# A change to a kernel

A Trainium2 kernel in raw Bass. Each change is traced through the code before it is run; then its result is given, and at the end why.

## The inputs

The reference program's inputs, by name, type and shape:

~~~text
x: float32 [16, 256, 256]
itok_B_0_6: int32 [16]
L0_cond_down_w: float32 [8, 256, 128]
L0_cond_down_b: float32 [8, 128]
L0_cond_up_w: float32 [8, 128, 256]
L0_cond_up_b: float32 [8, 256]
L0_cond_ln_g: float32 [8, 256]
L0_cond_ln_b: float32 [8, 256]
L0_ffn_gate_w: float32 [256, 8]
L0_ffn_gate_b: float32 [8]
L0_ffn_sh_w1: float32 [256, 1024]
L0_ffn_sh_b1: float32 [1024]
L0_ffn_sh_w2: float32 [1024, 256]
L0_ffn_sh_b2: float32 [256]
L0_ffn_ew1: float32 [8, 256, 1024]
L0_ffn_eb1: float32 [8, 1024]
L0_ffn_ew2: float32 [8, 1024, 256]
L0_ffn_eb2: float32 [8, 256]
~~~

## The kernel

This version passes the check below. Parts that the changes do not touch are left out, as marked.

~~~python
import itertools
from contextlib import ExitStack
import concourse.bass as bass
from concourse import mybir
F32 = mybir.dt.float32
F16 = mybir.dt.float16
I32 = mybir.dt.int32
U32 = mybir.dt.uint32
ALU = mybir.AluOpType
ACT = mybir.ActivationFunctionType
AX = mybir.AxisListType
B, S, D = 16, 256, 256
NE, I = 8, 1024
P = 128
NP = B // 2
TS = 256
NF = 2 * B * S // TS
NX = NF - 1 + NE
HS = TS // 2
CAP = B * S + TS
ROWS = NE * CAP + TS
RH = 2 * D + 8
EXPMASK = 0x7F800000
TINY = 1e-30
NOWHERE = 1 << 20
NM = NE + 4
FIRST = -7
NS = 4 * NP
def base(p):
    return 7 * p // 2 + FIRST
def at(s, o):
    return [p for p in range(NP) if s - base(p) == o]
def then(s, o):
    return [p for p in range(NP) if s - base(p) == o + (p < NP - 2)]
UNITS = [(NE, 0), (NE, 1)] + [(r, m) for r in range(NE) for m in range(2)]
NU = len(UNITS)
EARLY = 4
START = [-6, -2, 27, 27]
PACE = 6
def blocks(n):
    return 2 if n < NF else 1
def upto(n):
    return sum(blocks(k) for k in range(n))
def early(s, d):
    return [u for u in range(EARLY) if s == START[u] + d]
def late(n, c, d):
    return [u for u in range(EARLY, NU) if 4 * n + c - PACE * (u - EARLY) == d]
def adaln_moe(nc, x, xt, ids, wpack, vecs, gnb, gate_w, gate_b, w1, w2, b1, b2, out):
    ctx = ExitStack()
    with ctx:
        def sb(name, shape, dt):
            return ctx.enter_context(nc.sbuf_tensor(name, shape, dt))
        def sem(name):
            return ctx.enter_context(nc.semaphore(name))
        xs_d = nc.dram_tensor("xs_rows", (ROWS, RH // 2), I32, kind="Internal").ap()
# ... lines 56 to 72 left out
        wsel = sb("wsel", [P, 4, 3, 2], F32)
        etab = sb("etab", [1, 5 * NX + 2 * NE], I32)
        we = wreg[:, :].bitcast(F16)
        weu = we.rearrange("p (e m h n) -> p e m h n", e=NE, m=2, h=2)
        wsh = weu[:, NE - 1, :, :, :]
        def carve(first, end, *sizes):
            ends = list(itertools.accumulate(sizes, initial=first))
            assert ends[-1] <= end, (ends[-1], end)
            return [wreg[:, a:a + n] for a, n in zip(ends, sizes)]
        SLOT = [4096 * i for i in range(NE + 1)]
# ... lines 83 to 99 left out
        gwh = gwh_.bitcast(F16).rearrange("p (k n) -> p k n", k=2)
        idt = idt_[0:1, :].bitcast(I32)
        ups = ups_.rearrange("p (s d) -> p s d", s=3)
        gbs = gbs_.rearrange("p (s q d) -> p s q d", s=4, q=2)
# ... lines 104 to 109 left out
        MQ = MQ_.rearrange("p (r i q e) -> p r i q e", r=2, q=2, e=NE)
        PQ = PQ_.rearrange("p (i q e) -> p i q e", q=2, e=NE)
        pos = pos_.bitcast(I32).rearrange("p (r i q) -> p r i q", r=3, q=2)
        rw = rw_.rearrange("p (k i) -> p k i", i=4)
        xr = xr_.bitcast(F16).rearrange("p (r i n) -> p r i n", r=3, n=RH)
        acc = acc_.rearrange("p (r i d) -> p r i d", r=6, d=D)
        zpad = zpad_.bitcast(F16).rearrange("p (j n) -> p j n", j=2)
# ... lines 117 to 121 left out
        H = [ctx.enter_context(nc.psum_tensor(f"H{i}", [P, 512], F32)) for i in range(4)]
        Y = [ctx.enter_context(nc.psum_tensor(f"Y{i}", [P, 512], F32)) for i in range(2)]
        U = ctx.enter_context(nc.psum_tensor("U", [P, 512], F32))
        Z = ctx.enter_context(nc.psum_tensor("Z", [P, 512], F32))
        XS, XI, XM = sm[:, 0:1], sm[:, 1:2], sm[:, 2:3]
        HI_, TMP, WI, HB = sm[:, 3:4], sm[:, 4:5], sm[:, 5:6], sm[:, 6:7]
        XN, GM, TMP2 = sm[:, 7:8], sm[:, 8:9], sm[:, 9:10]
        small_max = sm[0:NM, 10:11]
        GS, GI, LS = sm[:, 11:12], sm[:, 14:15], sm[:, 15:16]
        M = H[3]
        LG = M[:, 0:64].rearrange("p (i n) -> p i n", i=4)
        RANK = M[:, 64:96].rearrange("p (i e) -> p i e", e=NE)
        COUNT = U[:, 0:NE]
        def bound(u):
            return (M if u < 2 else U)[:, 0:P]
        def part(u):
            return sm[:, 16 + u % 2:17 + u % 2]
        def scale_of(u):
            return sm[:, 12 + u % 2:13 + u % 2]
        def unit_dst(u):
            rank, m = UNITS[u]
            return wsh[:, m, :, :] if rank == NE else weu[:, rank, m, :, :]
        def xT16_of(p):
            return xT16[:, p % 3, :].rearrange("p (a t) -> p a t", a=4)
        def xTe_of(n):
            return xT16[:, (0, 0, 2)[n % 3], (n % 3 == 1) * 1024:(n % 3 == 1) * 1024 + 1024].rearrange("p (a t) -> p a t", a=4)
# ... lines 148 to 150 left out
        def yo_of(n):
            return (hhw, hlw)[n % 2]
        def acc_of(b):
            return acc[:, b // 2 % 6, 2 * (b % 2):2 * (b % 2) + 2, :]
        def yb_of(b):
            return yb[:, b // 2 % 2, b % 2, :]
        def bc(ap, shape):
            return ap.broadcast_to(shape)
# ... lines 159 to 163 left out
        d_tr = [sem(f"d_tr{i}") for i in range(3)]
        d_row = [sem(f"d_row{i}") for i in range(3)]
        d_out = [sem(f"d_out{i}") for i in range(6)]
        d_st = [sem(f"d_st{i}") for i in range(2)]
# ... lines 168 to 176 left out
        v_mxs, v_mxd, v_xs, v_gate, v_const, v_zpad = (sem("v_" + n) for n in ("mxs", "mxd", "xs", "gate", "const", "zpad"))
        v_y, v_rs, v_t, v_xl, v_L, v_M, v_sc, v_pos, v_meta = (sem("v_" + n) for n in ("y", "rs", "t", "xl", "L", "M", "sc", "pos", "meta"))
        v_lo, v_acc, v_scale, v_low, v_ptab, v_etab, v_ord, v_tot = (sem("v_" + n) for n in ("lo", "acc", "scale", "low", "ptab", "etab", "ord", "tot"))
        ve_lo, v_yo, v_sel = (sem("v_" + n) for n in ("elo", "yo", "sel"))
        q_set, q_ident, q_tri, q_iota = (sem("q_" + n) for n in ("set", "ident", "tri", "iota"))
        q_xb, q_xn, q_acc, q_tok, q_b2 = (sem("q_" + n) for n in ("xb", "xn", "acc", "tok", "b2"))
        q_root, v_var = sem("q_root"), sem("v_var")
        out_rows = out.rearrange("b s d -> (b s) d")
        def scattered(eng):
            for i in range(3):
                eng.wait_ge(d_row[i], 16 * 8 * len(range(i, NP, 3)))
        def stored(eng):
            for i in range(6):
                eng.wait_ge(d_out[i], 32 * len(range(i, NP, 6)))
        def stage_source(w, m, u):
            dst = stage[:, u % 2, :]
            if m == 0:
                return w.rearrange("a (k p) n -> p (a k) n", p=P), dst.rearrange("p (k n) -> p k n", k=2)
            return w.rearrange("a (k p) n -> p (a k) n", p=P), dst.rearrange("p (k n) -> p k n", k=8)
        def sync_program(sp):
            def load_x(b):
                if b >= 12:
                    sp.wait_ge(d_out[b // 2 % 6], 32)
                sp.dma_start(acc_of(b), x[b].rearrange("(j p) d -> p j d", p=P)).then_inc(d_x[b % 12], 16)
            def load_xT(b):
                if b >= 3:
                    sp.wait_ge(p_z, b - 2)
                sp.dma_start(xT[:, b % 3, :], xt[b].rearrange("p k n -> p (k n)")).then_inc(d_xT[b % 3], 16)
            def load_adapter(b):
                if b >= 3:
                    sp.wait_ge(p_up, b - 2)
                    sp.wait_ge(q_xb, b - 2)
                r = sp.value_load(idt[0:1, b:b + 1], min_val=0, max_val=NE - 1)
                sp.dma_start(wpk[:, b % 3, :], wpack[bass.ds(r, 1), :, :].rearrange("a p n -> p (a n)")).then_inc(d_wp[b % 3], 16)
                sp.dma_start(ups[:, b % 3, :], vecs[bass.ds(r, 1), 0:D].broadcast_to([P, D])).then_inc(d_up[b % 3], 16)
            def load_gb(b):
                if b >= 4:
                    sp.wait_ge(q_xn, b - 3)
                r = sp.value_load(idt[0:1, b:b + 1], min_val=0, max_val=NE - 1)
                sp.dma_start(gbs[:, b % 4, :, :].rearrange("p q d -> p (q d)"), vecs[bass.ds(r, 1), D:3 * D].broadcast_to([P, 2 * D])).then_inc(d_gb[b % 4], 16)
            def turn_rows(p):
                sp.wait_ge(v_xl, p + 1)
                if p >= 3:
                    sp.wait_ge(p_h, 8 * (p - 2))
                    sp.wait_ge(p_lg, p - 2)
                for i in range(4):
                    sp.dma_start_transpose(xT16_of(p)[:, :, i * P:(i + 1) * P], xr[:, p % 3, i, 0:2 * D]).then_inc(d_tr[p % 3], 16)
            def load_stage(u):
                rank, m = UNITS[u]
                if u == 2:
                    sp.wait_ge(v_ord, 1)
                sp.wait_ge(v_low, u - 1)
                e = sp.value_load(etab[0:1, 5 * NX + NE + rank:5 * NX + NE + rank + 1], min_val=0, max_val=NE - 1)
                src, dst = stage_source((w1, w2)[m][bass.ds(e, 1), :, :], m, u)
                sp.dma_start(dst, src).then_inc(d_st[u % 2], 16)
            def store_out(b):
                sp.wait_ge(v_acc, b + 1)
                sp.dma_start(out[b].rearrange("(j p) d -> p j d", p=P), acc_of(b)).then_inc(d_out[b // 2 % 6], 16)
            def pad(e):
                r = sp.value_load(etab[0:1, 5 * NX + e:5 * NX + e + 1], min_val=0, max_val=ROWS - TS)
                sp.dma_start(xs_d[bass.ds(r, TS), :].rearrange("(j p) n -> p j n", p=P), zpad[:, :, :].bitcast(I32)).then_inc(d_pad, 16)
            def load_rows(n):
                if n == 0:
                    scattered(sp)
                    sp.wait_ge(d_pad, 16 * (NE + 1))
                if n < 3:
                    sp.wait_ge(p_h, 8 * (NP - 1))
                    sp.wait_ge(p_lg, NP - 1)
                else:
                    sp.wait_ge(pe_h, 4 * (n - 2))
                nr = blocks(n) * P
                r = sp.value_load(etab[0:1, NX + n:NX + n + 1], min_val=0, max_val=ROWS - TS)
                sp.dma_start_transpose(xTe_of(n)[:, :, 0:nr], xs_d[bass.ds(r, nr), 0:D].bitcast(F16)).then_inc(d_xe[n % 3], 16)
                if n >= 6:
                    sp.wait_ge(d_add, 16 * upto(n - 5))
                sp.dma_start(xgm[:, n % 6, 0:blocks(n), :], xs_d[bass.ds(r, nr), D:RH // 2].bitcast(F32).rearrange("(j p) d -> p j d", p=P)).then_inc(d_me[n % 6], 16)
                if n >= 3:
                    sp.wait_ge(q_b2, upto(n - 2) + n - 2)
                e = sp.value_load(etab[0:1, n:n + 1], min_val=0, max_val=NE - 1)
                sp.dma_start(b2t[:, n % 3, :], b2[bass.ds(e, 1), :].broadcast_to([P, D])).then_inc(d_b2[n % 3], 16)
            sp.dma_start(idt[:, :], ids.rearrange("(a b) -> a b", a=1)).then_inc(d_ids, 16)
            load_xT(0)
            sp.wait_ge(d_ids, 16)
            load_adapter(0)
            load_x(0)
            load_xT(1)
            load_adapter(1)
            load_x(1)
            load_gb(0)
            load_gb(1)
            load_xT(2)
            load_adapter(2)
            load_x(2)
            load_x(3)
            for s in range(FIRST, NS):
                if s == 26:
                    load_stage(2)
                    load_stage(3)
                if s == 29:
                    sp.wait_ge(v_etab, 1)
                    for n in range(2):
                        load_rows(n)
                for p in at(s, -2):
                    if p >= 2:
                        load_x(2 * p)
                        load_x(2 * p + 1)
                    for b in range(max(3, 2 * p), 2 * p + 2):
                        load_xT(b)
                        load_adapter(b)
                for p in at(s, -1):
                    if p:
                        load_gb(2 * p)
                        load_gb(2 * p + 1)
                for p in at(s, 6):
                    turn_rows(p)
                if s >= 6 and s % 2 == 0:
                    store_out((s - 6) // 2)
                if s == 0:
                    sp.wait_ge(v_zpad, 1)
                    sp.dma_start(xs_d[NE * CAP:ROWS, :].rearrange("(j p) n -> p j n", p=P), zpad[:, :, :].bitcast(I32)).then_inc(d_pad, 16)
                    sp.dma_start(b2s[:, :], b2[NE:NE + 1, :].broadcast_to([P, D])).then_inc(d_b2s, 16)
                if s == 28:
                    sp.wait_ge(v_ptab, 1)
                    for e in range(NE):
                        pad(e)
            load_stage(EARLY)
            load_stage(EARLY + 1)
            for b in range(B - 3, B):
                store_out(b)
            for n in range(NX + 1):
                if n + 2 < NX:
                    load_rows(n + 2)
                for c in range(4):
                    for u in late(n, c, -8):
                        load_stage(u)
            sp.wait_ge(d_add, 16 * upto(NX))
        def gpsimd_program(pool):
            pool.memset(ident[:, :], 0.0).then_inc(q_set, 1)
            pool.memset(ones[:, :], 1.0).then_inc(q_set, 1)
            pool.memset(onesf[:, :], 1.0).then_inc(q_set, 1)
            pool.memset(half[:, :], -0.5).then_inc(q_set, 1)
            pool.wait_ge(q_set, 4)
            pool.affine_select(out=ident[:, :], in_=ident[:, :], compare_op=ALU.not_equal, fill=1.0, base=0,
                               pattern=[[-1, P]], channel_multiplier=1).then_inc(q_ident, 1)
            pool.affine_select(out=tri[:, :], in_=ones[:, :], compare_op=ALU.is_gt, fill=0.0, base=0,
                               pattern=[[1, P]], channel_multiplier=-1).then_inc(q_tri, 1)
            pool.iota(t3_[:, 0:NX].bitcast(I32), pattern=[[1, NX]], base=0, channel_multiplier=0).then_inc(q_iota, 1)
            def xb(b):
                pool.wait_ge(d_up[b % 3], 16 * (b // 3 + 1))
                pool.wait_ge(d_x[b % 12], 16 * (b // 12 + 1))
                if b >= 4:
                    pool.wait_ge(v_xl, b // 2 - 1)
                    pool.wait_ge(q_acc, b - 3)
                    pool.wait_ge(a_xh, b // 2 - 1)
                pool.tensor_tensor(yb_of(b).rearrange("p (j d) -> p j d", j=2), acc_of(b),
                                   bc(ups[:, b % 3, :].unsqueeze(1), [P, 2, D]), ALU.add).then_inc(q_xb, 1)
            def root(p):
                pool.wait_ge(v_var, p + 1)
                pool.tensor_tensor(rs[:, p % 2, 1, :], rs[:, p % 2, 0, :], half[:, :], ALU.pow).then_inc(q_root, 1)
            def rows(b):
                pool.wait_ge(v_t, b + 1)
                y = yb_of(b).rearrange("p (j d) -> p j d", j=2)
                pool.tensor_tensor(y, y, bc(gbs[:, b % 4, 1:2, :], [P, 2, D]), ALU.add).then_inc(q_xn, 1)
            def residual(b):
                pool.wait_ge(q_xn, b + 1)
                pool.tensor_tensor(acc_of(b), acc_of(b), yb_of(b).rearrange("p (j d) -> p j d", j=2), ALU.add).then_inc(q_acc, 1)
            def tokens(p):
                if p >= 3:
                    pool.wait_ge(d_row[p % 3], 16 * 8 * (p // 3))
                pool.iota(xr[:, p % 3, :, 2 * D + 6:RH].bitcast(I32), pattern=[[P, 4], [0, 1]], base=512 * p, channel_multiplier=1).then_inc(q_tok, 1)
            def scatter(p, i):
                pool.wait_ge(v_pos, p + 1)
                pool.wait_ge(v_meta, p + 1)
                pool.wait_ge(v_xl, p + 1)
                pool.wait_ge(q_tok, p + 1)
                for q in range(2):
                    pool.indirect_dma_start(xs_d, bass.IndirectOffsetOnAxis(pos[:, p % 3, i, q:q + 1], 0), xr[:, p % 3, i, :].bitcast(I32), None).then_inc(d_row[p % 3], 16)
            for s in range(FIRST, NS):
                for p in at(s, 3):
                    root(p)
                for p in at(s, 5):
                    rows(2 * p)
                    rows(2 * p + 1)
                for p in at(s, 0):
                    xb(2 * p)
                for p in at(s, 1):
                    xb(2 * p + 1)
                for p in at(s, 6):
                    residual(2 * p)
                    residual(2 * p + 1)
                    tokens(p)
                for p in range(NP):
                    for i in range(4):
                        if s == base(p) + (11 + i if p < NP - 2 else 10 + i // 2):
                            scatter(p, i)
            def weigh_bias(n):
                pool.wait_ge(v_sel, n + 1)
                pool.wait_ge(d_b2[n % 3], 16 * (n // 3 + 1))
                if n >= 2:
                    pool.wait_ge(v_yo, n - 1)
                for j in range(blocks(n)):
                    pool.tensor_scalar(b2w[:, n % 2, j, :], b2t[:, n % 3, :], wsel[:, n % 4, 0, j:j + 1], None, ALU.mult).then_inc(q_b2, 1)
                pool.wait_ge(q_b2, upto(n + 1) + n)
                pool.wait_ge(ae_b2, upto(n + 1))
                w = b2w[:, n % 2, 0:blocks(n), :]
                pool.tensor_tensor(w, w, b2f[:, 0:blocks(n), :], ALU.add).then_inc(q_b2, 1)
            def add_rows(n):
                pool.wait_ge(v_yo, n + 1)
                if n:
                    pool.wait_ge(d_add, 16 * upto(n))
                for j in range(blocks(n)):
                    pool.indirect_dma_start(out_rows, bass.IndirectOffsetOnAxis(xgm[:, n % 6, j, 3:4].bitcast(I32), 0), yo_of(n)[:, j, :],
                                            None, bounds_check=B * S - 1, oob_is_err=False, compute_op=ALU.add).then_inc(d_add, 16)
            weigh_bias(0)
            stored(pool)
            for n in range(1, NX):
                weigh_bias(n)
                add_rows(n - 1)
            add_rows(NX - 1)
        def scalar_program(act):
            def load_shared(m):
                src, dst = stage_source((w1, w2)[m][NE:NE + 1, :, :], m, m)
                act.dma_start(dst, src).then_inc(d_st[m], 16)
            for dst, src in ((gnb_t[:, :], gnb.rearrange("t e (a c) -> (t e a) c", c=32)),
                             (b1t[:, :, :], b1),
                             (gw[:, :, :], gate_w.rearrange("(k p) e -> p k e", p=P)),
                             (gb[:, :], gate_b.rearrange("(a e) -> a e", a=1).broadcast_to([P, NE]))):
                act.dma_start(dst, src, allow_slow_non_contiguous=True).then_inc(d_small, 16)
            load_shared(0)
            def relu(b):
                act.wait_ge(p_z, b + 1)
                if b >= 2:
                    act.wait_ge(p_up, b - 1)
                act.activation(zT[:, b % 2, :], Z[:, 0:256], ACT.Relu, bias=wpk[:, b % 3, 512:513]).then_inc(a_z, 1)
            def norm(p):
                act.wait_ge(v_rs, p + 1)
                r = rs[:, p % 2, :, :]
                for i in range(4):
                    y = yb[:, p % 2, i // 2, i % 2 * D:(i % 2 + 1) * D]
                    act.activation(y, y, ACT.Identity, bias=r[:, 5, i:i + 1], scale=r[:, 4, i:i + 1]).then_inc(a_n, 1)
            def high_rows(p):
                act.wait_ge(q_xn, 2 * p + 2)
                act.wait_ge(v_xs, 1)
                if p >= 3:
                    act.wait_ge(d_row[p % 3], 16 * 8 * (p // 3))
                    act.wait_ge(d_tr[p % 3], 16 * 4 * (p // 3))
                act.activation(xr[:, p % 3, :, 0:D], yb[:, p % 2, :, :].rearrange("p b (j d) -> p (b j) d", j=2), ACT.Copy, scale=XS).then_inc(a_xh, 1)
            def exps(p):
                act.wait_ge(v_sc, p + 1)
                act.activation(EX[:, p % 2, :, :], EX[:, p % 2, :, :], ACT.Exp).then_inc(a_ex, 1)
            def unit_out_free(u):
                rank, m = UNITS[u]
                if m == 0 and rank == 2:
                    act.wait_ge(v_xl, NP)
                    act.wait_ge(q_acc, B)
                    act.wait_ge(p_up, B)
                    act.wait_ge(v_etab, 1)
                    act.wait_ge(d_pad, 16 * (NE + 1))
                    scattered(act)
                if m == 0 and rank == 4:
                    stored(act)
                if m == 0 and rank == NE - 1:
                    act.wait_ge(p_y, B)
            def unit_sums(u):
                unit_out_free(u)
                act.wait_ge(d_st[u % 2], 16 * (u // 2 + 1))
                if u == 2:
                    act.wait_ge(v_ord, 1)
                if u >= 2:
                    act.wait_ge(p_sum, u - 1)
                act.activation(unit_dst(u)[:, 0, :], stage[:, u % 2, :], ACT.Abs, accum_out=part(u)).then_inc(a_sum, 1)
                rank, m = UNITS[u]
                if m == 0 and rank < NE:
                    e = act.value_load(etab[0:1, 5 * NX + NE + rank:5 * NX + NE + rank + 1], min_val=0, max_val=NE - 1)
                    act.activation(prmr[:, rank, :], prm[:, bass.ds(e, 1), :].rearrange("p a n -> p (a n)"), ACT.Copy).then_inc(a_prm, 1)
            def unit_high(u):
                act.wait_ge(a_sum, u + 1)
                act.wait_ge(v_scale, u + 1)
                act.activation(unit_dst(u)[:, 0, :], stage[:, u % 2, :], ACT.Copy, scale=scale_of(u)).then_inc(a_high, 1)
            def gelu(t, c):
                g = 8 * t + c
                pr = prm[:, NE, :]
                act.wait_ge(p_h, g + 1)
                act.wait_ge(v_scale, 1)
                if g >= 4:
                    act.wait_ge(v_lo, (g - 4) // 2 + 1)
                act.activation(hf[:, g % 4, :], H[g % 3][:, :], ACT.Gelu_apprx_tanh, bias=pr[:, c:c + 1], scale=pr[:, 8:9]).then_inc(a_g, 1)
            def high_h(t, q):
                pr = prm[:, NE, :]
                g = 8 * t + 2 * q
                act.wait_ge(a_g, g + 2)
                if t >= 2:
                    act.wait_ge(p_y, 2 * (t - 1))
                act.activation(hh[:, t % 2, q * 1024:(q + 1) * 1024], hf[:, g % 4:g % 4 + 2, :].rearrange("p a n -> p (a n)"), ACT.Copy, scale=pr[:, 9:10]).then_inc(a_hh, 1)
            for s in range(FIRST, NS):
                t, q = s // 4, s % 4
                if s >= 0:
                    gelu(t, 2 * q)
                    gelu(t, 2 * q + 1)
                    high_h(t, q)
                for p in at(s, 0):
                    relu(2 * p)
                for p in at(s, 1):
                    relu(2 * p + 1)
                for p in at(s, 5):
                    high_rows(p)
                for p in then(s, 8):
                    exps(p)
                for p in at(s, 4):
                    norm(p)
                if s < 4:
                    for u in early(s, 3):
                        unit_high(u)
                if s == 28:
                    unit_high(2)
                if s == 29:
                    unit_high(3)
                if s == FIRST + 1:
                    load_shared(1)
                for u in early(s, 0):
                    unit_sums(u)
            def gelu_tile(n, c):
                pr = prme[:, n % 3, :]
                if c == 0:
                    if n >= 3:
                        act.wait_ge(v_yo, n - 2)
                    r = act.value_load(etab[0:1, 4 * NX + n:4 * NX + n + 1], min_val=0, max_val=NE - 1)
                    act.activation(pr[:, 0:12], prmr[:, bass.ds(r, 1), 0:12].rearrange("p a n -> p (a n)"), ACT.Copy).then_inc(ae_prm, 1)
                    act.wait_ge(ae_prm, n + 1)
                act.wait_ge(pe_h, 4 * n + c + 1)
                if n:
                    act.wait_ge(ve_lo, 4 * (n - 1) + c + 1)
                else:
                    act.wait_ge(v_lo, 4 * NP)
                w = blocks(n) * P
                for half in range(2):
                    ch = 2 * c + half
                    act.activation(hf[:, c, half * w:(half + 1) * w], H[c][:, half * w:(half + 1) * w],
                                   ACT.Gelu_apprx_tanh, bias=pr[:, ch:ch + 1], scale=pr[:, 8:9]).then_inc(ae_g, 1)
            def first_bias(n):
                act.wait_ge(v_sel, n + 1)
                if n:
                    act.wait_ge(q_b2, upto(n) + n)
                else:
                    act.wait_ge(d_b2s, 16)
                for j in range(blocks(n)):
                    act.activation(b2f[:, j, :], b2s[:, :], ACT.Copy, scale=wsel[:, n % 4, 2, j:j + 1]).then_inc(ae_b2, 1)
            for n in range(NX):
                for c in range(4):
                    gelu_tile(n, c)
# ... lines 527 to 532 left out
        def vector_program(dve):
            own = itertools.count(1)
            def pow2(src, inverse, scale, tmp=TMP):
                dve.tensor_scalar(tmp.bitcast(I32), src.bitcast(I32), EXPMASK, None, ALU.bitwise_and).then_inc(v_own, 1)
                dve.wait_ge(v_own, next(own))
                dve.tensor_scalar(inverse, tmp, TINY, 2.0 ** -14, ALU.max, ALU.mult).then_inc(v_own, 1)
                dve.wait_ge(v_own, next(own))
                return dve.reciprocal(scale, inverse)
            dve.memset(zpad[:, :, :], 0.0).then_inc(v_own, 1)
            dve.wait_ge(v_own, next(own))
            dve.memset(zpad[:, :, 2 * D + 6:RH].bitcast(I32), NOWHERE).then_inc(v_zpad, 1)
            dve.memset(Mp[:, :, :, :], 0.0).then_inc(v_own, 1)
            next(own)
# ... lines 546 to 557 left out
            dve.wait_ge(q_iota, 1)
            dve.tensor_copy(k_iota[:, :], t3_[:, 0:NX].bitcast(I32)).then_inc(v_own, 1)
            dve.wait_ge(v_own, next(own))
            dve.tensor_copy(prm[:, :, 11:12], k_iota[:, 0:NE + 1].unsqueeze(2)).then_inc(v_own, 1)
# ... lines 562 to 568 left out
            dve.wait_ge(v_own, next(own))
            dve.tensor_scalar(mxd[0:NM, :], ident[0:NM, 0:NM], small_max, None, ALU.mult).then_inc(v_mxd, 1)
            dve.wait_ge(p_mxb, 1)
            dve.tensor_copy(mxa[:, :], U[:, 128:128 + NM]).then_inc(v_own, 1)
# ... lines 573 to 580 left out
            def gate_halves():
                pow2(mxa[:, NE + 3:NE + 4], GI, GS, TMP2).then_inc(v_own, 1)
                dve.wait_ge(v_own, next(own))
                dve.tensor_scalar(LS, GI, XI, None, ALU.mult).then_inc(v_own, 1)
                next(own)
                dve.tensor_scalar(gwh[:, :, 0:NE], gw[:, :, :], GS, None, ALU.mult).then_inc(v_own, 1)
                dve.wait_ge(v_own, next(own))
                dve.scalar_tensor_tensor(gwh[:, :, NE:2 * NE], gw[:, :, :], GS, gwh[:, :, 0:NE], ALU.mult, ALU.subtract).then_inc(v_gate, 1)
            def constants():
                dve.tensor_scalar(base16[:, :, :], bc(k_iota[0:1, 0:NE].unsqueeze(1), [1, 4, NE]), float(CAP), None, ALU.mult).then_inc(v_own, 1)
                next(own)
                dve.tensor_scalar(e_iota[0:1, :], k_iota[0:1, 0:NE + 1], float(CAP), None, ALU.mult).then_inc(v_own, 1)
                next(own)
                dve.tensor_scalar(j_iota[0:1, :], k_iota[0:1, 0:32], float(HS), None, ALU.mult).then_inc(v_own, 1)
                next(own)
                dve.tensor_scalar(r_kt[0:1, 0:NF], k_iota[0:1, 0:NF], float(TS), None, ALU.mult).then_inc(v_own, 1)
                next(own)
                dve.tensor_scalar(r_kt[0:1, NF:NX], k_iota[0:1, 0:NX - NF], float(HS), None, ALU.mult).then_inc(v_own, 1)
                dve.wait_ge(v_own, next(own))
                dve.tensor_tensor(ltri, bc(k_iota[0:1, 0:NE].unsqueeze(2), [1, NE, NE]), bc(k_iota[0:1, 0:NE].unsqueeze(1), [1, NE, NE]),
                                  ALU.is_ge).then_inc(v_const, 1)
            def unit_scale(u):
                rank, m = UNITS[u]
                pr = prm[:, NE, :] if rank == NE else prmr[:, rank, :]
                dve.wait_ge(p_sum, u + 1)
                if rank < NE:
# ... lines 607 to 611 left out
                if m == 0:
                    dve.tensor_scalar(pr[:, 8:9], WI, XI, None, ALU.mult).then_inc(v_own, 1)
                    next(own)
                    dve.tensor_scalar(HB, GM, XN, pr[:, 12:13], ALU.mult, ALU.add).then_inc(v_own, 1)
                    dve.wait_ge(v_own, next(own))
                    pow2(HB, HI_, pr[:, 9:10], TMP2).then_inc(v_scale, 1)
                else:
                    dve.tensor_scalar(pr[:, 10:11], WI, HI_, None, ALU.mult).then_inc(v_scale, 1)
                dve.wait_ge(v_scale, u + 1)
            def unit_low(u):
                dve.wait_ge(a_high, u + 1)
                dve.scalar_tensor_tensor(unit_dst(u)[:, 1, :], stage[:, u % 2, :], scale_of(u), unit_dst(u)[:, 0, :],
                                         ALU.mult, ALU.subtract).then_inc(v_low, 1)
# ... lines 625 to 638 left out
            def variances(p, n):
                dve.wait_ge(v_own, n)
                dve.tensor_scalar(rs[:, p % 2, 0, :], mv[:, p % 2, :, 1], 1e-5, None, ALU.add).then_inc(v_var, 1)
            def roots(p):
                m, r = mv[:, p % 2, :, :], rs[:, p % 2, :, :]
                dve.wait_ge(q_root, p + 1)
                dve.scalar_tensor_tensor(r[:, 2, :], r[:, 1, :], -0.5, r[:, 0, :], ALU.mult, ALU.mult).then_inc(v_own, 1)
                dve.wait_ge(v_own, next(own))
                dve.tensor_tensor(r[:, 3, :], r[:, 2, :], r[:, 1, :], ALU.mult).then_inc(v_own, 1)
                dve.wait_ge(v_own, next(own))
                dve.scalar_tensor_tensor(r[:, 4, :], r[:, 3, :], 1.5, r[:, 1, :], ALU.add, ALU.mult).then_inc(v_own, 1)
                dve.wait_ge(v_own, next(own))
                dve.scalar_tensor_tensor(r[:, 5, :], m[:, :, 0], -1.0, r[:, 4, :], ALU.mult, ALU.mult).then_inc(v_rs, 1)
            def gain(b):
                dve.wait_ge(a_n, 2 * b + 2)
                dve.wait_ge(d_gb[b % 4], 16 * (b // 4 + 1))
                y = yb_of(b).rearrange("p (j d) -> p j d", j=2)
                dve.tensor_tensor(y, y, bc(gbs[:, b % 4, 0:1, :], [P, 2, D]), ALU.mult).then_inc(v_t, 1)
            def low_rows(p):
                dve.wait_ge(a_xh, p + 1)
                dve.scalar_tensor_tensor(xr[:, p % 3, :, D:2 * D], yb[:, p % 2, :, :].rearrange("p b (j d) -> p (b j) d", j=2), XS,
                                         xr[:, p % 3, :, 0:D], ALU.mult, ALU.subtract).then_inc(v_xl, 1)
            def choose(p):
                r = p % 2
                L = Lg[:, r, :, :]
# ... lines 664 to 688 left out
            def place(p):
                r = p % 2
                dve.wait_ge(p_rank, p + 1)
                dve.tensor_tensor(PQ, MQ[:, r, :, :, :], bc(RANK.unsqueeze(2), [P, 4, 2, NE]), ALU.mult).then_inc(v_own, 1)
                dve.wait_ge(v_own, next(own))
                if p >= 3:
                    dve.wait_ge(d_row[p % 3], 16 * 8 * (p // 3))
                with nc.allow_low_precision("positions"):
                    dve.reduce_sum(pos[:, p % 3, :, :], PQ, AX.X).then_inc(v_pos, 1)
            def weigh(p):
                r = p % 2
                m = xr[:, p % 3, :, 2 * D:RH].bitcast(F32)
                dve.wait_ge(a_ex, p + 1)
                dve.reduce_sum(rw[:, 0, :], EX[:, r, :, :], AX.X).then_inc(v_own, 1)
# ... lines 703 to 713 left out
                if p >= 3:
                    dve.wait_ge(d_row[p % 3], 16 * 8 * (p // 3))
                dve.tensor_tensor(m[:, :, 0], rw[:, 5, :], rw[:, 4, :], ALU.mult).then_inc(v_own, 1)
                next(own)
                dve.tensor_tensor(m[:, :, 1], rw[:, 2, :], rw[:, 4, :], ALU.mult).then_inc(v_own, 1)
                dve.wait_ge(v_own, next(own))
                dve.tensor_copy(m[:, :, 2], ix8[:, r, :, 0]).then_inc(v_meta, 1)
            cnt, cs, es, bd, hv, pr2, od, cm, fz, gz, dl, dg = (t0_[0:1, k * NE:k * NE + NE] for k in range(12))
            cf, bs, rz = (t0_[0:1, k:k + NE + 1] for k in (96, 108, 120))
# ... lines 723 to 752 left out
            def running(dst, src):
                dve.tensor_tensor(lw, ltri, bc(src.unsqueeze(1), sq), ALU.mult).then_inc(v_own, 1)
                dve.wait_ge(v_own, next(own))
                dve.reduce_sum(dst, lw, AX.X).then_inc(v_own, 1)
                dve.wait_ge(v_own, next(own))
            def tile_counts():
                dve.tensor_tensor(lw, eq, bc(cnt.unsqueeze(1), sq), ALU.mult).then_inc(v_own, 1)
                next(own)
                dve.tensor_scalar(bs[:, 0:NE], es, float(CAP), None, ALU.mult).then_inc(v_own, 1)
                next(own)
                dve.tensor_copy(bs[:, NE:NE + 1], e_iota[0:1, NE:NE + 1]).then_inc(v_own, 1)
# ... lines 764 to 789 left out
                running(cm, fz)
                dve.tensor_scalar(cf[:, 1:NE + 1], cm, float(NF), None, ALU.min).then_inc(v_own, 1)
                next(own)
                dve.scalar_tensor_tensor(dl, fz, -float(TS), bd, ALU.mult, ALU.add).then_inc(v_own, 1)
                dve.wait_ge(v_own, next(own))
            def tables():
# ... lines 796 to 802 left out
                dve.wait_ge(v_own, next(own))
                dve.tensor_scalar(gz, gz, 0.0, None, ALU.max).then_inc(v_own, 1)
                next(own)
                dve.tensor_tensor(dg, rz[:, 1:NE + 1], rz[:, 0:NE], ALU.subtract).then_inc(v_own, 1)
# ... lines 807 to 817 left out
                next(own)
                dve.tensor_scalar(etab[0:1, 4 * NX:5 * NX], t3[:, 0, :], float(NE - 1), None, ALU.min).then_inc(v_own, 1)
                dve.wait_ge(v_own, next(own))
                dve.reduce_sum(t3[:, 1, :], tg, AX.X).then_inc(v_own, 1)
# ... lines 822 to 831 left out
                next(own)
                dve.tensor_scalar(etab[0:1, 3 * NX:4 * NX], t3[:, 0, :], 4.0, None, ALU.add).then_inc(v_own, 1)
                dve.wait_ge(v_own, next(own))
                sc = [1, NX, NE - 1]
# ... lines 836 to 841 left out
            def low_h(t, q):
                pr = prm[:, NE, :]
                g = 8 * t + 2 * q
                dve.wait_ge(a_hh, 4 * t + q + 1)
                if t >= 2:
                    dve.wait_ge(p_y, 2 * (t - 1))
                dve.scalar_tensor_tensor(hl[:, t % 2, q * 1024:(q + 1) * 1024], hf[:, g % 4:g % 4 + 2, :].rearrange("p a n -> p (a n)"), pr[:, 9:10],
                                         hh[:, t % 2, q * 1024:(q + 1) * 1024], ALU.mult, ALU.subtract).then_inc(v_lo, 1)
            def shared_rows(b):
                pr = prm[:, NE, :]
                dve.wait_ge(p_y, b + 1)
                dve.wait_ge(q_acc, b + 1)
                a = acc_of(b).rearrange("p j d -> p (j d)")
                dve.scalar_tensor_tensor(a, Y[b % 2][:, :], pr[:, 10:11], a, ALU.mult, ALU.add).then_inc(v_acc, 1)
            for s in range(FIRST, NS):
                t, q = s // 4, s % 4
                for p in at(s, 2):
                    statistics(2 * p)
                for p in at(s, 3):
                    variances(p, statistics(2 * p + 1))
                if s == 26:
                    order()
                if s >= 6 and s % 2 == 0:
                    shared_rows((s - 6) // 2)
                for p in at(s, 6):
                    low_rows(p)
                for p in at(s, 4):
                    roots(p)
                for p in at(s, 5):
                    gain(2 * p)
                    gain(2 * p + 1)
# ... lines 873 to 898 left out
            def split_h(n, c):
# ... lines 900 to 902 left out
                if n >= 2:
                    dve.wait_ge(pe_y, n - 1)
                else:
                    dve.wait_ge(p_y, B - 2 + 2 * n)
                dve.wait_ge(ae_g, 8 * n + 2 * c + 2)
                dve.tensor_scalar(hh[:, n % 2, dst], hf[:, c, 0:w], pr[:, 9:10], None, ALU.mult).then_inc(v_own, 1)
                dve.wait_ge(v_own, next(own))
                dve.scalar_tensor_tensor(hl[:, n % 2, dst], hf[:, c, 0:w], pr[:, 9:10], hh[:, n % 2, dst],
                                         ALU.mult, ALU.subtract).then_inc(ve_lo, 1)
            def select(n):
# ... lines 913 to 916 left out
                if n >= 4:
                    dve.wait_ge(q_b2, upto(n - 3) + n - 3)
                    dve.wait_ge(v_yo, n - 3)
                dve.tensor_scalar(w[:, 2, :], m[:, :, 2], pr[:, 11:12], None, ALU.is_equal).then_inc(v_own, 1)
                next(own)
                dve.scalar_tensor_tensor(w[:, 0, :], m[:, :, 2], pr[:, 11:12], m[:, :, 0], ALU.is_equal, ALU.mult).then_inc(v_own, 1)
                dve.wait_ge(v_own, next(own))
                dve.tensor_tensor(w[:, 0, :], w[:, 0, :], m[:, :, 1], ALU.add).then_inc(v_sel, 1)
                dve.wait_ge(v_sel, n + 1)
                dve.tensor_scalar(w[:, 1, :], w[:, 0, :], pr[:, 10:11], None, ALU.mult).then_inc(v_own, 1)
                dve.wait_ge(v_own, next(own))
            def evacuate(n):
                dve.wait_ge(pe_y, n + 1)
                dve.wait_ge(q_b2, upto(n + 1) + n + 1)
                if n >= 2:
                    dve.wait_ge(d_add, 16 * upto(n - 1))
                for j in range(blocks(n)):
                    t = dve.scalar_tensor_tensor(yo_of(n)[:, j, :], Y[n % 2][:, j * D:(j + 1) * D], wsel[:, n % 4, 1, j:j + 1],
                                                 b2w[:, n % 2, j, :], ALU.mult, ALU.add)
                t.then_inc(v_yo, 1)
            for n in range(NX + 1):
                if n < NX:
                    select(n)
                    for c in range(4):
# ... lines 941 to 943 left out
                        for u in late(n, c, 4):
                            unit_scale(u)
                        if n == 0 and c == 0:
                            shared_rows(B - 3)
                        if n == 0 and c == 3:
                            shared_rows(B - 2)
                            shared_rows(B - 1)
                if n >= 1:
                    evacuate(n - 1)
        def tensor_program(pe):
# ... lines 954 to 959 left out
            def unit_bound(u):
                pe.wait_ge(a_sum, u + 1)
                if u:
                    pe.wait_ge(v_scale, u)
                if u == 2:
                    pe.wait_ge(v_ord, 1)
                pe.matmul(bound(u), part(u).broadcast_to([P, P]), ident[:, :], start=True, stop=True).then_inc(p_sum, 1)
            def down(b):
                pe.wait_ge(d_wp[b % 3], 16 * (b // 3 + 1))
                pe.wait_ge(d_xT[b % 3], 16 * (b // 3 + 1))
                if b:
                    pe.wait_ge(a_z, b)
                for k in range(2):
                    t = pe.matmul(Z[:, 0:256], wpk[:, b % 3, k * P:(k + 1) * P], xT[:, b % 3, k * 256:(k + 1) * 256],
                                  start=k == 0, stop=k == 1)
                t.then_inc(p_z, 1)
            def up(b):
                pe.wait_ge(a_z, b + 1)
                if b:
                    pe.wait_ge(v_y, b)
                else:
                    pe.wait_ge(v_xs, 1)
                for j in range(2):
                    t = pe.matmul(U[:, j * D:(j + 1) * D], zT[:, b % 2, j * P:(j + 1) * P], wpk[:, b % 3, 256:512], start=True, stop=True)
                t.then_inc(p_up, 1)
            def logits(p):
                pe.wait_ge(d_tr[p % 3], 16 * 4 * (p // 3 + 1))
                pe.wait_ge(v_gate, 1)
                if p:
                    pe.wait_ge(v_pos, p)
                else:
                    pe.wait_ge(v_scale, 2)
                xp = xT16_of(p)
# ... lines 993 to 1011 left out
            def total():
                pe.wait_ge(v_tot, NP)
                pe.wait_ge(v_y, B)
                pe.matmul(COUNT, ones[:, :], Mp[:, NP % 2, 7, :], start=True, stop=True).then_inc(p_cnt, 1)
            def gemm1(t, c):
                g = 8 * t + c
                if c == 0:
                    pe.wait_ge(d_tr[t % 3], 16 * 4 * (t // 3 + 1))
                    if t == 0:
                        pe.wait_ge(v_low, 1)
                if g >= 3:
                    pe.wait_ge(a_g, g - 2)
                xp = xT16_of(t)
                for n, (k, h, a) in enumerate((k, h, a) for k in range(2) for h, a in ((0, 0), (0, 2), (1, 0))):
                    m = pe.matmul(H[g % 3][:, :], wsh[:, 0, h, k * 1024 + c * P:k * 1024 + c * P + P], xp[:, a + k, :], start=n == 0, stop=n == 5)
                m.then_inc(p_h, 1)
            def gemm2(t, j):
                pe.wait_ge(v_lo, 4 * t + 4)
                b = 2 * t + j // 2
                if j % 2 == 0 and b >= 2:
                    pe.wait_ge(v_acc, b - 1)
                if t == 0 and j == 0:
                    pe.wait_ge(v_low, 2)
                for c in range(8):
                    for n, (hx, h) in enumerate(((hh, 0), (hh, 1), (hl, 0))):
                        m = pe.matmul(Y[b % 2][:, j % 2 * D:(j % 2 + 1) * D], hx[:, t % 2, c * 512 + j * P:c * 512 + (j + 1) * P],
                                      wsh[:, 1, h, c * D:(c + 1) * D], start=c == 0 and n == 0, stop=c == 7 and n == 2)
                if j % 2:
                    m.then_inc(p_y, 1)
            for s in range(FIRST, NS):
# ... lines 1042 to 1051 left out
                for p in then(s, 7):
                    logits(p)
                for p in at(s, 1):
                    up(2 * p)
                    down(2 * p + 1)
                for p in at(s, 2):
                    up(2 * p + 1)
                for p in at(s, 0):
                    down(2 * p)
                if s < 4:
# ... lines 1062 to 1071 left out
            def expert_gemm1(n, e):
                pe.wait_ge(d_xe[n % 3], 16 * (n // 3 + 1))
                xp = xTe_of(n)
                for c in range(4):
                    if n:
                        pe.wait_ge(ae_g, 8 * (n - 1) + 2 * c + 2)
                    else:
                        pe.wait_ge(a_g, 8 * NP)
                    w = blocks(n) * P
                    for half in range(2):
                        col = (2 * c + half) * P
                        for i, (k, h, a) in enumerate((k, h, a) for k in range(2) for h, a in ((0, 0), (0, 2), (1, 0))):
                            m = pe.matmul(H[c][:, half * w:(half + 1) * w], we[:, bass.ds(e + h * 2048 + k * 1024 + col, P)],
                                          xp[:, a + k, 0:w], start=i == 0, stop=i == 5)
                    m.then_inc(pe_h, 1)
                    for u in late(n, c, 4):
                        unit_bound(u)
            def expert_gemm2(n, e):
                pe.wait_ge(ve_lo, 4 * n + 4)
                if n >= 2:
                    pe.wait_ge(v_yo, n - 1)
                else:
                    pe.wait_ge(v_acc, B - 1 + n)
                w = blocks(n) * P
                for j in range(blocks(n)):
                    for c in range(8):
                        for i, (hx, h) in enumerate(((hh, 0), (hh, 1), (hl, 0))):
                            m = pe.matmul(Y[n % 2][:, j * D:(j + 1) * D], hx[:, n % 2, c * w + j * P:c * w + (j + 1) * P],
                                          we[:, bass.ds(e + 4096 + h * 2048 + c * D, D)], start=c == 0 and i == 0, stop=c == 7 and i == 2)
                m.then_inc(pe_y, 1)
            ahead = {}
            for n in range(NX + 1):
                if n < NX:
                    now = slot
                    if n < NF:
                        pe.wait_ge(v_low, ready)
                    else:
                        pe.wait_ge(v_low, NU)
                    expert_gemm1(n, slot)
# ... lines 1111 to 1116 left out
                k = n + NX - NF + 1
                if n < NF - 1 and NF <= k < NX:
                    ahead[k] = pe.value_load(etab[0:1, 2 * NX + k:2 * NX + k + 1], min_val=0, max_val=8192 * (NE - 1))
                if n == 0:
                    for j in range(4):
                        gemm2(NP - 1, j)
                else:
                    expert_gemm2(n - 1, before)
                before = now
# ... lines 1126 to 1131 left out
def kernel(**inputs):
# ... lines 1133 to 1137 left out
    lay = {
        "x": g["x"],
        "xt": g["x"].reshape(B, S, 2, P).transpose(0, 3, 2, 1),
        "ids": g["itok_B_0_6"],
        "wpack": np.concatenate([wd[:, 0:P, :], wd[:, P:2 * P, :], wu, g["L0_cond_down_b"][:, :, None]], axis=2),
        "vecs": np.concatenate([g["L0_cond_up_b"], g["L0_cond_ln_g"], g["L0_cond_ln_b"]], axis=1),
        "gnb": np.stack([g["L0_cond_ln_g"], g["L0_cond_ln_b"]]),
        "gate_w": g["L0_ffn_gate_w"],
        "gate_b": g["L0_ffn_gate_b"],
        "w1": np.concatenate([g["L0_ffn_ew1"], g["L0_ffn_sh_w1"][None]]),
        "w2": np.concatenate([g["L0_ffn_ew2"], g["L0_ffn_sh_w2"][None]]),
        "b1": np.concatenate([g["L0_ffn_eb1"], g["L0_ffn_sh_b1"][None]]).reshape(NE + 1, I // P, P).transpose(2, 0, 1),
        "b2": np.concatenate([g["L0_ffn_eb2"], g["L0_ffn_sh_b2"][None]]),
    }
    nc = bacc.Bacc("TRN2", target_bir_lowering=False, num_devices=1)
    arrays, args = {}, []
    for name, a in lay.items():
        arrays[f"in_{name}"] = np.ascontiguousarray(a)
        args.append(nc.dram_tensor(f"in_{name}", a.shape, mybir.dt.from_np(a.dtype), kind="ExternalInput").ap())
    args.append(nc.dram_tensor("out_y", (B, S, D), F32, kind="ExternalOutput").ap())
# ... lines 1158 to 1161 left out
~~~

## The check

Each version is built for the chip and then run in the instruction-level simulator with its race detector on. The run must end, and the outputs must be finite and agree with the reference within bounds. A version can fail by a data race, a semaphore race, a deadlock, NaN or inf, wrong values, a read of memory that it has not written, or a refusal by the build. The simulator fills memory that was never written with NaN and refuses most reads of bytes that still belong to an earlier tile. The race detector takes semaphore waits and drains, with what follows from them, as order. Queue order serves between TensorE's matmuls and transposes, except in the row-tile case below; on another engine it does not order a compute instruction's write after an earlier compute instruction's read, whatever the distance. It also counts as data races, when nothing orders them, two engines on one PSUM bank and 32-partition quadrant, reads included; two matmuls from different row tiles of one tiling mode into one bank and quadrant; and two Pool instructions in which different Q7 cores both read or both write the same 16 partitions, the cores being counted from each operand's start partition. A wait on an engine's compute instruction covers its earlier compute instructions. Most reads of SBUF or PSUM bytes last written under another tensor's name are refused, padding included.

## Change 1, to the kernel above

~~~diff
--- before.py
+++ after.py
@@ -344,31 +344,58 @@
                 if p >= 3:
                     pool.wait_ge(d_row[p % 3], 16 * 8 * (p // 3))
                 pool.iota(xr[:, p % 3, :, 2 * D + 6:RH].bitcast(I32), pattern=[[P, 4], [0, 1]], base=512 * p, channel_multiplier=1).then_inc(q_tok, 1)
-            def scatter(p, i):
-                pool.wait_ge(v_pos, p + 1)
-                pool.wait_ge(v_meta, p + 1)
-                pool.wait_ge(v_xl, p + 1)
-                pool.wait_ge(q_tok, p + 1)
-                for q in range(2):
-                    pool.indirect_dma_start(xs_d, bass.IndirectOffsetOnAxis(pos[:, p % 3, i, q:q + 1], 0), xr[:, p % 3, i, :].bitcast(I32), None).then_inc(d_row[p % 3], 16)
+            def scatter(p, i, q):
+                if (i, q) == (0, 0):
+                    pool.wait_ge(v_pos, p + 1)
+                    pool.wait_ge(v_meta, p + 1)
+                    pool.wait_ge(v_xl, p + 1)
+                    pool.wait_ge(q_tok, p + 1)
+                pool.indirect_dma_start(xs_d, bass.IndirectOffsetOnAxis(pos[:, p % 3, i, q:q + 1], 0), xr[:, p % 3, i, :].bitcast(I32), None).then_inc(d_row[p % 3], 16)
+            def even(s, o, i, q):
+                for p in at(s, o):
+                    if p % 2 == 0 and p < NP - 2:
+                        scatter(p, i, q)
+            def odd(s, o, i, q):
+                for p in at(s, o):
+                    if p % 2 and p < NP - 2:
+                        scatter(p, i, q)
             for s in range(FIRST, NS):
+                even(s, 14, 3, 0)
+                odd(s, 15, 3, 1)
                 for p in at(s, 3):
                     root(p)
+                odd(s, 14, 2, 1)
+                even(s, 13, 1, 1)
                 for p in at(s, 5):
                     rows(2 * p)
+                odd(s, 12, 0, 0)
+                even(s, 12, 0, 1)
+                for p in at(s, 5):
                     rows(2 * p + 1)
+                odd(s, 12, 0, 1)
+                even(s, 12, 1, 0)
                 for p in at(s, 0):
                     xb(2 * p)
                 for p in at(s, 1):
                     xb(2 * p + 1)
+                even(s, 14, 3, 1)
+                odd(s, 12, 1, 0)
+                odd(s, 14, 3, 0)
+                even(s, 11, 0, 0)
                 for p in at(s, 6):
                     residual(2 * p)
+                odd(s, 13, 1, 1)
+                even(s, 13, 2, 0)
+                for p in at(s, 6):
                     residual(2 * p + 1)
                     tokens(p)
-                for p in range(NP):
+                odd(s, 13, 2, 0)
+                even(s, 13, 2, 1)
+                for p in range(NP - 2, NP):
                     for i in range(4):
-                        if s == base(p) + (11 + i if p < NP - 2 else 10 + i // 2):
-                            scatter(p, i)
+                        if s == base(p) + 10 + i // 2:
+                            scatter(p, i, 0)
+                            scatter(p, i, 1)
             def weigh_bias(n):
                 pool.wait_ge(v_sel, n + 1)
                 pool.wait_ge(d_b2[n % 3], 16 * (n // 3 + 1))
~~~

### Trace

1. The hunk, in order.
   - `scatter(p, i)` becomes `scatter(p, i, q)`. Its four waits (`v_pos`, `v_meta`, `v_xl`, `q_tok`) run only for `(i, q) == (0, 0)`, and each call issues one indirect DMA from `xr` slot p % 3 to `xs_d`, incrementing `d_row[p % 3]`.
   - New helpers `even` and `odd` filter `at(s, o)` by the parity of p and by p < 6.
   - The Pool loop places single scatters between `root`, `rows`, `xb`, `residual` and `tokens`.
   - The old tail loop now covers only p = 6 and 7, with both q values.
   - No buffer, shape or semaphore is new.

2. Schedule numbers. NP = 8 and NS = 32. `base` gives -7, -4, 0, 3, 7, 10, 14, 17 for p = 0..7. The steps from p to p+1, p+2, p+3, p+4 are 3, 7, 10, 14 for even p and 4, 7, 11, 14 for odd p.

3. Is every (i, q) issued once?
   - Even p: offset 11 gives 00. Offset 12 gives 01 and 10. Offset 13 gives 11, 20 and 21. Offset 14 gives 30 and 31. That is eight.
   - Odd p: offset 12 gives 00, 01 and 10. Offset 13 gives 11 and 20. Offset 14 gives 21 and 30. Offset 15 gives 31. That is eight.
   - p = 6 runs at s = 24 and 25, and p = 7 at s = 27 and 28, four scatters per step.
   - The last odd step is p = 5 at s = 25 and the first even one is p = 0 at s = 4, both inside -7..31. Each p adds 8·16 = 128 to its semaphore, as `16 * 8 * (p // 3)` and `scattered` require.

4. Is (0,0) really first for each p, given that the waits hang on it? Text order inside a step matters.
   - Even p: 00 is alone at offset 11. At 12, `even(s, 12, 0, 1)` precedes `even(s, 12, 1, 0)`.
   - Odd p, offset 12: `odd(s, 12, 0, 0)` stands above `odd(s, 12, 0, 1)` and `odd(s, 12, 1, 0)`.
   - p = 6, 7: i = 0 with q = 0 comes first.
   - The waits are on Pool's own instruction stream, so everything issued after them stands behind them. The values only rise and nothing clears them. The seven later scatters need exactly the same thresholds, so `pos`, the three metadata columns, the high and low halves and the token ids are all written before any read.

5. Do the removed repeat waits drop an order that some other Pool instruction used?
   - For odd p the four waits move from the end of step +11 to step +12, after `rows(2 * p)` for p+2, since rows sits at offset 5 and the distance is 7.
   - That `rows` has its own `pool.wait_ge(v_t, b + 1)`. The earlier `xb` of p+2 has `pool.wait_ge(v_xl, b // 2 - 1)`, with b // 2 - 1 = p + 1, so the reuse of `yb` half p % 2 is ordered after `low_rows(p)` by that line.
   - `root` waits `v_var`, which Vector issues after the earlier reads of that `rs` half, and `residual` waits `q_xn`. `tokens` has its own `d_row` wait. None leans on a scatter wait.

6. Can Pool block on itself? `tokens(p)` for p >= 3 waits for all eight scatters of p-3.
   - p = 3: tokens at s = 9, p = 0 finishes at -7 + 14 = 7.
   - p = 4: s = 13 against -4 + 15 = 11.
   - p = 5: 16 against 14.
   - p = 6: 20 against 18.
   - p = 7: 23 against 21.
   All scatters are queued before the wait.

7. Can the later (3,1) of odd tiles close a cycle through Scalar? `high_rows(p)` waits `d_row[p % 3]` at offset 5.
   - p = 4: Scalar waits at s = 12 and the last scatter of p = 1 is at the very top of Pool's step 11.
   - p = 6: s = 19 against 18.
   - Pool's top-of-step position follows directly on the end of step +14, where i = 3 stood before. `even(s, 14, 3, 0)` above it carries no wait and never coincides with it, since no base distance is 1. No new blocking instruction comes before it.

8. Can moved scatters stop on `v_pos` or `v_meta` before Pool supplies what they need? The bodies of `choose` and part of `weigh`, and Vector's schedule for them, are left out.
   - For odd p the wait now stands later than before: every Pool instruction that preceded it still does, and `rows` of p+2 is added.
   - For even p at offset 11, the neighbours that could follow it in the step are `residual` and `tokens` of a tile 5 steps on, and no such distance exists. The only old neighbour is `xb` of p+3 at offset 1 (distance 10), which still precedes it. The wait has the same predecessors.
   - What was reachable at the old point is thus reachable at the new one.

9. Could the added predecessor of the odd wait need that scatter? `rows(2(p+2))` waits `v_t` from `gain` of p+2. That needs `norm` and `roots` of p+2, and `xb` of p+2, whose waits include `v_xl` p+1, `q_acc` and `a_xh` p+1. No link asks for scatters of p. Their count on `d_row[p % 3]` is first needed for p+3.

10. `xb` of p+4 (distance 14) sits between scatters of p.
    - It waits `v_xl` and `a_xh` at p+3, that is `low_rows` and `high_rows` of p+2. `high_rows(p+2)` needs scatters of p-1.
    - For odd p, p-1 is even and ends at its offset 14, which is base(p) + 11. For even p, p-1 is odd and ends at its offset 15, also base(p) + 11. Both lie before base(p) + 14.
    - Scatters left behind that `xb` (31 for even; 30 and 31 for odd) are not awaited there.

11. Does an increment of tile p+3 mix with a wait for tile p on the same `d_row`? `scatter(p+3, 0, 0)` comes after `tokens(p+3)` on Pool, which waits for the full 128·((p+3) // 3). So the next tile's increments start only after p's set is complete. The Trainium skill warns that two DMAs in flight may fill each other's count. Here only whole-group totals are awaited, so mixing within the eight does no harm.

12. Slot reuse of `xr`: with tiles p-1, p and p+1 interleaved, slots are p % 3 and distinct. Writers of slot p % 3 for p+3 are `high_rows`, `tokens`, `weigh` (each with a `d_row` wait) and `low_rows` (behind `a_xh`). `place` waits `d_row` before rewriting `pos`. The scatter operands are those of the old call, so legality is unchanged. Destination rows are the same positions.

13. Later consumers: `scattered(sp)` at s = 29 and `scattered(act)` need 384, 384 and 256. All of it is issued by Pool's s = 28, as before.

14. Weighing. The riskiest access is a later scatter without its own waits, reading `pos` and `xr`. It closes at `if (i, q) == (0, 0):`, because that call heads each tile's sequence on the one Pool queue. The delayed `d_row` completion was the other risk, and it lands before each waiter. No fault was found. The unseen Vector schedule leaves little doubt, since the waits stand no earlier than before. The forecast is that the version passes.

Verdict before the run: it passes the check (chance of passing: 93 in 100).

### Result

The version passed the check. It also gave the right result on a Trainium2 chip.

## Why change 1 passed

A near version deadlocked:

~~~text
DeadlockException: Deadlock detected!
simulate(): machine quiescent with 5 timeline(s) still parked — deadlock:
  Core 0: PL waits for an instruction of its own.
  Core 0: PL is stuck at I-2982 (RegisterMove, just before kernel.py:357): d_row2 (Sem136) is 240 and must be >= 256. PL I-2996 (DMACopy, kernel.py:357) would add 16, but comes 9 instructions after this wait, on the same engine.
  Core 0: SP is stuck at I-926 (EventSemaphore, just before kernel.py:248): d_row0 (Sem134) is 256 and must be >= 384. PL I-2983 (DMACopy, kernel.py:357) would add 16, but comes 1 instruction after I-2982, where PL is stuck; 7 more instructions would add to it.
[cut]
~~~

From that version to this one:

~~~diff
--- before.py
+++ after.py
@@ -351,8 +351,4 @@
                     pool.wait_ge(v_xl, p + 1)
                     pool.wait_ge(q_tok, p + 1)
-                if p >= NP - 2 and q == 0 and i:
-                    pool.wait_ge(d_row[p % 3], 16 * (8 * (p // 3) + 2 * i))
-                elif p >= NP - 2 and q == 0:
-                    pool.wait_ge(d_row[(p - 1) % 3], 16 * 8 * ((p - 1) // 3 + 1))
                 pool.indirect_dma_start(xs_d, bass.IndirectOffsetOnAxis(pos[:, p % 3, i, q:q + 1], 0), xr[:, p % 3, i, :].bitcast(I32), None).then_inc(d_row[p % 3], 16)
             def even(s, o, i, q):
~~~

The easiest place to break is the handover from p = 5 to p = 6. With `base` 10 and 14, `odd(s, 15, 3, 1)` issues p = 5's last scatter at s = 25. The tail loop's `if s == base(p) + 10 + i // 2:` issues `scatter(6, 0, 0)` at the end of s = 24, ahead of it on Pool's in-order queue.

The passing `scatter` waits there only under `if (i, q) == (0, 0):` for `v_pos`, `v_meta`, `v_xl` and `q_tok`. The printed writers of p = 6, such as `place`, wait on `d_row[0]` for p = 0 and 3, never on p = 5.

The near version added `pool.wait_ge(d_row[(p - 1) % 3], 16 * 8 * ((p - 1) // 3 + 1))`. For p = 6 that is `d_row[2]` >= 256. By then p = 2 has given 128 and seven scatters of p = 5 have given 112, which is the printed 240. The missing 16 is I-2996, behind the wait. SP's `scattered` then lacks p = 6's eight increments: 256 of 384.

The rule, from the message and the code: an engine must not wait for an increment that it issues itself further on. With that wait removed, Pool reaches I-2996's counterpart.

The trace in hindsight. The forecast was right. Steps 4, 6 and 10 carry it: (0,0) heads each tile, and `tokens`, `high_rows` and `xb` need only tiles whose scatters are already queued.

Step 7 is false where it says "No new blocking instruction comes before it." For p = 5, (3,1) moves to s = 25, so the four p = 6 scatters of s = 24, with the four waits of `scatter(6, 0, 0)`, now precede it. Formerly p = 5's i = 3 came before p = 6 in that step. Those waits do not need p = 5 in the printed lines, so the conclusion survives, but the spot where the near version hung was not examined.

Step 8 admits that `choose`, part of `weigh` and Vector's schedule are left out. The pass settles that doubt for the simulator.

To carry over. When indirect DMAs are spread over later steps of one in-order queue, list for each semaphore wait on that queue which increments stand after it in program order, especially where a tail group with its own offsets overtakes the previous tile's last DMA.
